# A change to a kernel

A Trainium2 kernel in Tile for eight cores. Each change is traced through the code before it is run; then its result is given, and at the end why.

## The inputs

From the reference program:

~~~python
kernel_name = 'mk_sandwich_d1_jaxref_r8_e93ccf'
~~~

The reference program's inputs, by name, type and shape, before any split over the cores:

~~~text
L0_attn_hidden_states: bfloat16 [2, 2048, 128]
L0_attn_q_w: bfloat16 [128, 128]
L0_attn_q_b: bfloat16 [128]
L0_attn_k_w: bfloat16 [128, 128]
L0_attn_k_b: bfloat16 [128]
L0_attn_v_w: bfloat16 [128, 128]
L0_attn_v_b: bfloat16 [128]
L0_attn_o_w: bfloat16 [128, 128]
L0_attn_o_b: bfloat16 [128]
L0_ffn_Wqkv: bfloat16 [6, 128, 3072]
L0_ffn_q_scale: bfloat16 [6, 64]
L0_ffn_k_scale: bfloat16 [6, 64]
L0_ffn_Wo: bfloat16 [6, 1024, 128]
L0_ffn_ln_g: bfloat16 [6, 128]
L0_ffn_ln_b: bfloat16 [6, 128]
L0_ffn_W1: bfloat16 [6, 128, 682]
L0_ffn_b1: bfloat16 [6, 682]
L0_ffn_W2: bfloat16 [6, 341, 128]
L0_ffn_b2: bfloat16 [6, 128]
~~~

## The kernel

This version passes the check below.

~~~python
import numpy as np
import ml_dtypes
import concourse.bass as bass
from contextlib import ExitStack
from concourse import mybir
from concourse.ap import AP
F32 = mybir.dt.float32
BF = mybir.dt.bfloat16
AF = mybir.ActivationFunctionType
OP = mybir.AluOpType
AX = mybir.AxisListType
NT = 768
NA = 832
DEPTH = 6
SYNC = mybir.DependencyInfo(mybir.DependencyClass.Sync, mybir.DependencyReason.DATA)
NOSYNC = mybir.DependencyInfo(mybir.DependencyClass.NoSync, mybir.DependencyReason.DATA)
NEG = -1e30
def input_shard_spec():
    return {}
def _bf(a):
    return np.ascontiguousarray(a).astype(ml_dtypes.bfloat16)
def _rot_tables():
    half = np.arange(0, 64, 2, dtype=np.float64)
    inv_freq = 1.0 / 10000.0 ** (half / 64)
    base = (half + 0.4 * 64) / (1.4 * 64)
    def mat(pos, sign):
        fr = pos * inv_freq
        sc = base ** (sign * pos / 16.0)
        c = np.cos(fr) * sc
        s = np.sin(fr) * sc
        m = np.zeros((128, 128))
        for h in range(2):
            o = 64 * h
            for d in range(32):
                m[o + d, o + d] = c[d]
                m[o + d + 32, o + d + 32] = c[d]
                m[o + d + 32, o + d] = -s[d]
                m[o + d, o + d + 32] = s[d]
        return m
    tq = np.stack([mat(p, 1.0) for p in range(64)], axis=1)
    tk = np.stack([mat(p, -1.0) for p in range(-32, 64)], axis=1)
    return _bf(tq), _bf(tk)
def _consts():
    kk = np.arange(128)[:, None]
    r64 = np.arange(64)[None, :]
    mA = np.where((kk >= r64) & (kk <= r64 + 64), 0.0, NEG)
    kb = (np.arange(128) % 64)[:, None]
    r32 = np.arange(32)[None, :]
    mB = np.where((kb >= r32) & (kb <= r32 + 32), 0.0, NEG)
    maskA = np.tile(mA, (1, 8))
    maskB = np.tile(mB, (1, 16))
    ident = np.eye(128)
    onesm = np.full((128, 128), 1.0 / 128)
    hm = np.zeros((128, 16))
    for h in range(16):
        hm[8 * h : 8 * h + 8, h] = 1.0
    return _bf(np.concatenate([maskA, maskB, ident, onesm, hm], axis=1))
def _valids():
    v = np.ones((8, 128, 32), np.float32)
    for c in range(8):
        vl = 0.0 if c % 4 == 0 else 1.0
        vr = 0.0 if c % 4 == 3 else 1.0
        v[c, :, 0] = vl
        v[c, :, 1] = vr
        for m in range(12):
            for p in range(128):
                a = 64 * m + p
                v[c, p, 2 + m] = vl if a < 288 else (vr if a >= 800 else 1.0)
        for f in range(1, 12):
            for p in range(128):
                s = 64 * f - 32 + 32 * (p // 64) + (p % 64)
                v[c, p, 14 + f] = vl if s < 256 else 1.0
    return v
def trace(tasks):
    free = dict.fromkeys(("pe", "act", "dve", "pool", "sp"), 0.0)
    room = dict(qkx=2, ko=2, v=2, oT=2, A=2)
    freed = {k: 0.0 for k in room}
    done_at = {}
    live = []
    waiting = list(enumerate(tasks))
    while waiting or live:
        for it in list(waiting):
            idx, (key, deps, space, fn, args) = it
            if all(d in done_at for d in deps):
                waiting.remove(it)
                live.append(dict(t=max([space] + [done_at[d] for d in deps]), idx=idx, g=fn(*args), key=key, step=None))
        best = None
        for z in live:
            if z["step"] is None:
                try:
                    z["step"] = next(z["g"])
                    if z["step"][0] not in ("acq", "rel"):
                        z["step"] = ("run",) + z["step"]
                except StopIteration:
                    z["step"] = ("end",)
            k = z["step"]
            if k[0] == "acq":
                if room[k[1]] == 0:
                    continue
                st = max(z["t"], freed[k[1]])
            elif k[0] == "run":
                st = max([z["t"]] + [free[e] for e in k[2]])
            else:
                st = z["t"]
            if best is None or (st, z["idx"]) < best[0]:
                best = ((st, z["idx"]), z)
        (st, _), z = best
        k = z["step"]
        z["step"] = None
        if k[0] == "end":
            live.remove(z)
            done_at[z["key"]] = z["t"]
        elif k[0] == "acq":
            room[k[1]] -= 1
            z["t"] = st
        elif k[0] == "rel":
            room[k[1]] += 1
            freed[k[1]] = z["t"]
        else:
            for e, d in k[2].items():
                free[e] = max(free[e], st) + d
            z["t"] = st + k[1]
    return done_at
def kernel(tc, ins, outs):
    nc = tc.nc
    out = outs[0]
    tq_np, tk_np = _rot_tables()
    c_np = _consts()
    d_tq = nc.inline_tensor(tq_np, name="rot_q")
    d_tk = nc.inline_tensor(tk_np, name="rot_k")
    d_c = nc.inline_tensor(c_np, name="cst_bf")
    d_v = nc.inline_tensor(_valids(), name="cst_valid")
    d_id = nc.inline_tensor(np.eye(128).astype(np.float32), name="cst_idf")
    x_flat = ins["L0_attn_hidden_states"][:, :, :].flatten_outer_dims()
    pid = nc.partition_id()
    own = pid * 512
    left = ((pid + 7) % 8) * 512
    right = ((pid + 1) % 8) * 512
    with ExitStack() as es:
        cp = es.enter_context(tc.tile_pool(name="cst", bufs=1))
        lw = es.enter_context(tc.tile_pool(name="lw", bufs=2))
        wp = es.enter_context(tc.tile_pool(name="work", bufs=2))
        pq = es.enter_context(tc.tile_pool(name="psQ", bufs=2, space=bass.MemoryType.PSUM))
        pr = es.enter_context(tc.tile_pool(name="psR", bufs=2, space=bass.MemoryType.PSUM))
        po = es.enter_context(tc.tile_pool(name="psO", bufs=3, space=bass.MemoryType.PSUM))
        pm = es.enter_context(tc.tile_pool(name="psM", bufs=1, space=bass.MemoryType.PSUM))
        dp = es.enter_context(tc.tile_pool(name="dram", bufs=3, space=bass.MemoryType.DRAM))
        blk = tc.block(schedule_with_timeline_sim=True)
        blk.__enter__()
        nc.scalar.preload_act_table_set("natural_log_exp_and_others")
        xr = cp.tile([128, 6, 128], BF, name="xr")
        vt = cp.tile([128, 32], F32, name="vt")
        cb = cp.tile([128, 512 + 512 + 128 + 128 + 16], BF, name="cb")
        idf = cp.tile([128, 128], F32, name="idf")
        vob = cp.tile([128, 2, 128], BF, name="vob")
        pr1 = cp.tile([32, 128], BF, name="pr1")
        pr2 = cp.tile([36, 128], BF, name="pr2")
        qkb = cp.tile([128, 2, DEPTH, 64], BF, name="qkb")
        tq = cp.tile([128, 64, 128], BF, name="tq")
        tk = cp.tile([128, 96, 128], BF, name="tk")
        chunks = [(0, 128), (128, 128), (256, 85), (341, 128), (469, 128), (597, 85)]
        nc.gpsimd.memset(pr2[:], 0.0)
        hT = QT = KT = waT = lwA = xa = wa = None
        def load_a():
            nonlocal hT, QT, KT, waT, lwA, xa, wa
            lwA = lw.tile([128, 3072], BF, tag="wqkv", name="lwA")
            hT = lwA[:, 0:NA]
            QT = lwA[:, NA : 2 * NA]
            KT = lwA[:, 2 * NA : 3 * NA]
            waT = lwA[:, 3 * NA : 3 * NA + 512].rearrange("p (a b) -> p a b", b=128)
            xa = lw.tile([128, 7, 128], BF, tag="wo", name="xa")
            wa = wp.tile([128, 4, 128], BF, tag="ge", name="wa")
            nc.sync.dma_start(out=xa[:, 0:2, :], in_=x_flat[bass.ds(left + 224, 256), :].rearrange("(i p) d -> p i d", p=128))
            nc.sync.dma_start(out=xa[0:32, 2, :], in_=x_flat[bass.ds(left + 480, 32), :])
            nc.sync.dma_start(out=xa[32:128, 2, :], in_=x_flat[bass.ds(own, 96), :])
            nc.sync.dma_start(out=xa[:, 3:6, :], in_=x_flat[bass.ds(own + 96, 384), :].rearrange("(i p) d -> p i d", p=128))
            nc.sync.dma_start(out=xa[0:32, 6, :], in_=x_flat[bass.ds(own + 480, 32), :])
            nc.sync.dma_start(out=xa[32:64, 6, :], in_=x_flat[bass.ds(right, 32), :])
        def load_wa():
            for i, k in enumerate(("q_w", "k_w", "v_w", "o_w")):
                nc.scalar.dma_start(out=wa[:, i, :], in_=ins["L0_attn_" + k][:, :])
        load_a()
        nc.scalar.dma_start(out=cb[:], in_=d_c[:, :])
        load_wa()
        nc.scalar.dma_start(out=vt[:], in_=d_v[bass.ds(pid, 1), :, :].rearrange("o p f -> (o p) f"))
        r = 30
        for k in ("q_b", "k_b"):
            nc.gpsimd.dma_start(out=pr1[r : r + 1, :], in_=ins["L0_attn_" + k][:].unsqueeze(0))
            r += 1
        for i, k in enumerate(("v_b", "o_b")):
            nc.gpsimd.dma_start(out=vob[:, i, :], in_=ins["L0_attn_" + k][:].unsqueeze(0).broadcast_to([128, 128]))
        r = 0
        for k in ("ln_g", "ln_b", "b2"):
            nc.sync.dma_start(out=pr1[r : r + 6, :], in_=ins["L0_ffn_" + k][:, :])
            r += 6
        for k in ("q_scale", "k_scale"):
            for h in range(2):
                nc.sync.dma_start(out=pr1[r : r + 6, 64 * h : 64 * h + 64], in_=ins["L0_ffn_" + k][:, :])
            r += 6
        nc.sync.dma_start(out=xr[:, 0:2, :], in_=x_flat[bass.ds(left + 256, 256), :].rearrange("(i p) d -> p i d", p=128))
        nc.sync.dma_start(out=xr[:, 2:6, :], in_=x_flat[bass.ds(own, 512), :].rearrange("(i p) d -> p i d", p=128))
        nc.sync.dma_start(out=idf[:], in_=d_id[:, :])
        for i, k in enumerate(("q_scale", "k_scale")):
            nc.sync.dma_start(
                out=qkb[:, i, :, :].rearrange("p l d -> p (l d)"),
                in_=ins["L0_ffn_" + k][:, :].rearrange("l d -> (l d)").unsqueeze(0).broadcast_to([128, 384]),
            )
        for i, (c0, cn) in enumerate(chunks):
            nc.sync.dma_start(out=pr2[6 * i : 6 * i + 6, 0:cn], in_=ins["L0_ffn_b1"][:, c0 : c0 + cn])
        maskA = cb[:, 0:512]
        maskB = cb[:, 512:1024]
        ident = cb[:, 1024:1152]
        onesm = cb[:, 1152:1280]
        hm = cb[:, 1280:1296]
        wqkv, wo, w1, w2 = [], [], [], []
        def load_weights(l):
            eng = nc.sync
            t = lw.tile([128, 3072], BF, tag="wqkv", name=f"wqkv{l}")
            eng.dma_start(out=t[:], in_=ins["L0_ffn_Wqkv"][l, :, :])
            wqkv.append(t)
            t = lw.tile([128, 8, 128], BF, tag="wo", name=f"wo{l}")
            eng.dma_start(out=t[:], in_=ins["L0_ffn_Wo"][l, :, :].rearrange("(c p) o -> p c o", p=128))
            wo.append(t)
            t = lw.tile([128, 682], BF, tag="w1", name=f"w1{l}")
            eng.dma_start(out=t[:], in_=ins["L0_ffn_W1"][l, :, :])
            w1.append(t)
            t = lw.tile([128, 3, 128], BF, tag="w2", name=f"w2{l}")
            eng.dma_start(out=t[:, 0:2, :], in_=ins["L0_ffn_W2"][l, 0:256, :].rearrange("(c p) o -> p c o", p=128))
            eng.dma_start(out=t[0:85, 2, :], in_=ins["L0_ffn_W2"][l, 256:341, :])
            w2.append(t)
        eps5 = cp.tile([128, 1], F32, name="eps5")
        nc.vector.memset(eps5[:], 1e-5)
        def inputs_a():
            mvA = wp.tile([128, 7, 2], F32, name="mvA", bufs=1)
            rsA = wp.tile([128, 7], F32, name="rsA", bufs=1)
            nc.vector.memset(mvA[:], 1.0)
            for i in range(7):
                n = 128 if i < 6 else 64
                st = wp.tile([128, 6], F32, tag="bst", name="bst", bufs=4)
                nc.vector.bn_stats(st[0:n], xa[0:n, i, :])
                nc.vector.bn_aggr(mvA[0:n, i, :], st[0:n])
            nc.scalar.activation(rsA[:], mvA[:, :, 1], AF.Ln, bias=eps5[:, 0:1])
            nc.scalar.activation(rsA[:], rsA[:], AF.Exp, scale=-0.5)
            for i in range(7):
                n = 128 if i < 6 else 64
                h = wp.tile([128, 128], BF, tag="onA", name="h")
                nc.vector.tensor_scalar(h[0:n, :], xa[0:n, i, :], mvA[0:n, i, 0:1], rsA[0:n, i : i + 1], OP.subtract, OP.mult)
                tp = pq.tile([128, 1024], BF, tag="q", name="tp")
                nc.tensor.transpose(tp[:, 0:n], h[0:n, :], ident[0:n, 0:n])
                nc.scalar.copy(hT[:, 128 * i : 128 * i + n], tp[:, 0:n])
            tpw = pr.tile([128, 1024], BF, tag="r", name="tpw")
            for i in range(4):
                nc.tensor.transpose(tpw[:, 128 * i : 128 * i + 128], wa[:, i, :], ident)
            nc.vector.tensor_copy(lwA[:, 3 * NA : 3 * NA + 512], tpw[:, 0:512])
        inputs_a()
        pr1x = cp.tile([32, 128], BF, name="pr1x")
        nc.vector.tensor_copy(pr1x[:], pr1[:])
        tp1 = pm.tile([128, 1024], BF, tag="m", name="tp1")
        nc.tensor.transpose(tp1[:, 0:32], pr1x[:], ident[0:32, 0:32])
        par1 = cp.tile([128, 32], F32, name="par1")
        nc.vector.tensor_copy(par1[:], tp1[:, 0:32])
        def project_a():
            for j in range(2):
                sl = slice(416 * j, 416 * j + 416)
                pj = pr.tile([128, 512], F32, tag="r", name="pj")
                nc.tensor.matmul(pj[:, 0:416], waT[:, 0, :], hT[:, sl])
                nc.vector.tensor_scalar(QT[:, sl], pj[:, 0:416], par1[:, 30:31], 1.0 / np.sqrt(8.0), OP.add, OP.mult)
                pk = po.tile([128, 512], F32, tag="o", name="pk")
                nc.tensor.matmul(pk[:, 0:416], waT[:, 1, :], hT[:, sl])
                nc.scalar.activation(KT[:, sl], pk[:, 0:416], AF.Identity, bias=par1[:, 31:32])
            nc.vector.tensor_scalar(KT[:, 0:288], KT[:, 0:288], vt[:, 0:1], None, OP.mult)
            nc.vector.tensor_scalar(KT[:, 800:832], KT[:, 800:832], vt[:, 1:2], None, OP.mult)
        project_a()
        nc.gpsimd.tensor_copy(tk[:, 0, 0:1], hT[:, 0:1])
        nc.gpsimd.tensor_copy(tq[:, 0, 0:1], hT[:, 0:1])
        load_weights(0)
        nc.sync.dma_start(out=tk[:], in_=d_tk[:, :, :])
        nc.sync.dma_start(out=tq[:], in_=d_tq[:, :, :])
        def late_params():
            pr2x = wp.tile([36, 128], BF, tag="onA", name="pr2x")
            nc.vector.tensor_copy(pr2x[:], pr2[:])
            nc.tensor.transpose(tp1[:, 64:100], pr2x[:], ident[0:36, 0:36])
            nc.vector.tensor_copy(par2[:], tp1[:, 64:100])
            nc.vector.tensor_copy(lnb_bf[:], par1[:, 6:12])
            nc.vector.tensor_tensor(qk_t[:], par1[:, 18:30], par1[:, 18:30], OP.mult)
            nc.vector.tensor_scalar(qk_t[:], qk_t[:], 1e-12, 2e-6, OP.is_lt, OP.mult)
            nc.vector.tensor_tensor(qk_fix[:], par1[:, 18:30], qk_t[:], OP.add)
            nc.vector.tensor_tensor(qk_t[:], qk_fix[:], qk_fix[:], OP.mult)
            nc.vector.reciprocal(iqk2[:], qk_t[:])
            nc.gpsimd.memset(wss[:], 0.0)
            for i in range(4):
                for h in range(2):
                    nc.gpsimd.tensor_copy(wss[64 * h : 64 * h + 64, :, i, 2 * i + h], iqk2[64 * h : 64 * h + 64, 6 * (i // 2) : 6 * (i // 2) + 6])
            qkt = wp.tile([128, 768], BF, tag="ge", name="qkt")
            qkf = qkb[:].rearrange("p a l d -> p (a l d)")
            nc.gpsimd.tensor_tensor(qkt[:], qkf, qkf, OP.mult)
            nc.gpsimd.tensor_scalar(qkt[:], qkt[:], 1e-12, 2e-6, OP.is_lt, OP.mult)
            nc.gpsimd.tensor_tensor(qkf, qkf, qkt[:], OP.add)
        par2 = cp.tile([128, 36], F32, name="par2")
        lnb_bf = cp.tile([128, 6], BF, name="lnb_bf")
        qk_fix = cp.tile([128, 12], F32, name="qk_fix")
        qk_t = cp.tile([128, 12], F32, name="qk_t")
        iqk2 = cp.tile([128, 12], F32, name="iqk2")
        wss = cp.tile([128, DEPTH, 4, 32], BF, name="wss")
        rdall = cp.tile([128, 672], F32, name="rdall")
        nc.gpsimd.memset(rdall[:], 1.0)
        def ln_tok(src, dst, n):
            st = wp.tile([128, 6], F32, tag="bst", name="bst", bufs=4)
            mv = wp.tile([128, 2], F32, tag="bmv", name="bmv", bufs=4)
            nc.vector.bn_stats(st[0:n], src)
            nc.vector.bn_aggr(mv[0:n], st[0:n])
            rs = wp.tile([128, 1], F32, tag="rs", name="rs", bufs=4)
            nc.scalar.activation(rs[0:n], mv[0:n, 1:2], AF.Ln, bias=eps5[0:n, 0:1])
            nc.scalar.activation(rs[0:n], rs[0:n], AF.Exp, scale=-0.5)
            nc.vector.tensor_scalar(dst, src, mv[0:n, 0:1], rs[0:n, 0:1], OP.subtract, OP.mult)
        x1 = cp.tile([128, 6, 128], F32, name="x1")
        zT = cp.tile([128, NT], F32, name="zT")
        xsA = cp.tile([128, NT + 1], BF, name="xs0")
        nc.gpsimd.memset(xsA[64:128, 0:1], 0.0)
        def skew(dst, src, a, b):
            nc.gpsimd.tensor_copy(dst[0:64, a:b], src[0:64, a:b])
            nc.gpsimd.tensor_copy(dst[64:128, a + 1 : b + 1], src[64:128, a:b])
            if a < 256 <= b:
                nc.vector.tensor_scalar(dst[64:128, 256:257], dst[64:128, 256:257], vt[64:128, 0:1], None, OP.mult)
        def softmax_rows(s3, n, g, k):
            mx = wp.tile([128, 8], F32, tag="rd", name="mx", bufs=4)
            nc.vector.tensor_reduce(mx[0:n, 0:g], s3, AX.X, OP.max)
            sm = wp.tile([128, 512], F32, tag="on", name="sm")
            sm3 = sm[0:n, 0 : g * k].rearrange("p (h k) -> p h k", k=k)
            nc.vector.tensor_tensor(sm3, s3, mx[0:n, 0:g].unsqueeze(2).broadcast_to([n, g, k]), OP.subtract)
            pn = wp.tile([128, 512], BF, tag="ge", name="pn")
            nc.scalar.activation(pn[0:n, 0 : g * k], sm[0:n, 0 : g * k], AF.Exp, scale=1.0 if k == 128 else 8.0)
            return pn
        def tile_a(t, safe=False):
            yield "acq", "A"
            oA = po.tile([128, 16, 9], F32, tag="o", name="oA")
            for u in range(2):
                m = 2 * t + u
                QX = wp.tile([128, 16, 64], BF, tag="on", name="QX")
                (nc.vector if u else nc.gpsimd).tensor_tensor(
                    QX[:],
                    QT[:, 32 + 64 * m : 96 + 64 * m].unsqueeze(1).broadcast_to([128, 16, 64]),
                    hm.unsqueeze(2).broadcast_to([128, 16, 64]),
                    OP.mult,
                )
                pv = pq.tile([128, 512], F32, tag="q", name="pv")
                nc.tensor.matmul(pv[:, 0:128], hT[:, 64 * m : 64 * m + 128], waT[:, 2, :])
                va = wp.tile([128, 16, 9], BF, tag="va", name="va", bufs=3)
                nc.gpsimd.memset(va[:, :, 8:9], 1.0)
                nc.vector.tensor_tensor(
                    va[:, :, 0:8], pv[:, 0:128].rearrange("p (h d) -> p h d", d=8), vob[:, 0, :].rearrange("p (h d) -> p h d", d=8), OP.add
                )
                if m < 5 or m == 11:
                    nc.vector.tensor_scalar(va[:, :, 0:8], va[:, :, 0:8], vt[:, 2 + m : 3 + m], None, OP.mult)
                yield 0.8, dict(dve=0.9, pool=0.9, pe=0.1)
                pT = wp.tile([128, 16, 64], BF, tag="pT", name="pTa", bufs=4)
                for k in range(4 if safe else 0):
                    s = pr.tile([128, 512], F32, tag="r", name="ss_a")
                    s3 = s[0:64].rearrange("p (h k) -> p h k", k=128)
                    nc.tensor.matmul(s3, maskA[:, 0:64], ident.unsqueeze(1).broadcast_to([128, 4, 128]), start=True, stop=False, skip_group_check=True)
                    for hh in range(4):
                        nc.tensor.matmul(s3[:, hh, :], QX[:, 4 * k + hh, :], KT[:, 64 * m : 64 * m + 128], start=False, stop=True, skip_group_check=True)
                    pn = softmax_rows(s3, 64, 4, 128)
                    tq_ = po.tile([128, 1024], BF, tag="o", name="tpa")
                    for hh in range(4):
                        nc.tensor.transpose(tq_[:, 64 * hh : 64 * hh + 64], pn[0:64, 128 * hh : 128 * hh + 128], ident[0:64, 0:64])
                    nc.vector.tensor_copy(pT[:, 4 * k : 4 * k + 4, :].rearrange("p h q -> p (h q)"), tq_[:, 0:256])
                for k in range(0 if safe else 2):
                    s = pr.tile([128, 512], F32, tag="r", name="s")
                    nc.tensor.matmul(s[:], ident, maskA, start=True, stop=False)
                    nc.tensor.matmul(
                        s[:], KT[:, 64 * m : 64 * m + 128], QX[:, 8 * k : 8 * k + 8, :].rearrange("p h q -> p (h q)"), start=False, stop=True
                    )
                    nc.scalar.activation(pT[:, 8 * k : 8 * k + 8, :].rearrange("p h q -> p (h q)"), s[:], AF.Exp)
                yield 1.6, dict(pe=0.9, act=1.0)
                for h in range(16):
                    nc.tensor.matmul(oA[64 * u : 64 * u + 64, h, :], pT[:, h, :], va[:, h, :], start=(h == 0), stop=(h == 15), skip_group_check=True)
                yield 0.6, dict(pe=0.5)
            if safe:
                rd = wp.tile([128, 16], F32, tag="rdA", name="rdA")
                rd = rd[:, :]
            else:
                rd = rdall[:, 192 + 16 * t : 208 + 16 * t]
            nc.vector.reciprocal(rd, oA[:, :, 8])
            with tc.high_priority():
                on = wp.tile([128, 16, 8], BF, tag="onA", name="onA")
                nc.vector.tensor_tensor(on[:], oA[:, :, 0:8], rd.unsqueeze(2).broadcast_to([128, 16, 8]), OP.mult)
            yield "rel", "A"
            yield 0.8, dict(dve=0.4)
            with tc.high_priority():
                tp = pm.tile([128, 1024], BF, tag="m", name="tp")
                nc.tensor.transpose(tp[:, 0:128], on[:].rearrange("p h d -> p (h d)"), ident)
                aT = wp.tile([128, 128], BF, tag="aT", name="aT")
                nc.scalar.copy(aT[:], tp[:, 0:128])
            yield 0.7, dict(pe=0.1, act=0.2)
            with tc.high_priority():
                py = pm.tile([128, 512], F32, tag="m", name="py")
                nc.tensor.matmul(py[:, 0:128], aT[:], waT[:, 3, :])
                yo = wp.tile([128, 128], F32, tag="yo", name="yo")
                nc.vector.tensor_tensor(yo[:], py[:, 0:128], vob[:, 1, :], OP.add)
            yield 0.7, dict(pe=0.1, dve=0.2)
            with tc.high_priority():
                yn = wp.tile([128, 128], F32, tag="yn", name="yn")
                ln_tok(yo[:], yn[:], 128)
                nc.vector.tensor_tensor(x1[:, t, :], yn[:], xr[:, t, :], OP.add)
            yield 2.2, dict(act=0.3, dve=0.8)
            with tc.high_priority():
                z = wp.tile([128, 128], F32, tag="yo", name="z")
                ln_tok(x1[:, t, :], z[:], 128)
            yield 2.0, dict(act=0.3, dve=0.6)
            with tc.high_priority():
                pz = pm.tile([128, 512], F32, tag="m", name="pz")
                nc.tensor.transpose(pz[:, 0:128], z[:], idf[:])
                nc.vector.tensor_copy(zT[:, 128 * t : 128 * t + 128], pz[:, 0:128])
                skew(xsA, zT, 128 * t, 128 * t + 128)
            yield 1.5, dict(pe=0.2, dve=0.2, pool=0.5)
        x = zT
        layers = [dict() for _ in range(DEPTH + 1)]
        layers[0]["xs"] = xsA
        starts = [1, 1, 2, 2, 3, 3]
        def layer_prep(l):
            f0 = starts[l]
            for i in (1, 0):
                wv = wqkv[l][:, 1024 * i : 1024 * i + 1024].rearrange("p (h d) -> p h d", d=64)
                nc.gpsimd.tensor_tensor(wv, wv, qkb[:, i, l, :].unsqueeze(1).broadcast_to([128, 16, 64]), OP.mult)
            pb = pm.tile([128, 512], F32, tag="m", name="pb")
            for i, (c0, cn) in enumerate(chunks):
                nc.tensor.matmul(pb[0:cn, i : i + 1], w1[l][:, c0 : c0 + cn], lnb_bf[:, l : l + 1], start=True, stop=True, skip_group_check=True)
            b1e = wp.tile([128, 6], F32, tag="b1e", name="b1e")
            p2v = par2[:].rearrange("p (c l) -> p c l", l=6)
            for cs, cn in ((slice(0, 2), 128), (slice(3, 5), 128), (slice(2, 3), 85), (slice(5, 6), 85)):
                nc.vector.tensor_tensor(b1e[0:cn, cs], pb[0:cn, cs], p2v[0:cn, cs, l], OP.add)
            layers[l]["wqkf"] = wqkv[l]
            layers[l]["b1e"] = b1e
        def layer_tiles(l):
            f0 = starts[l]
            xsF = wp.tile([128, NT + 1], BF, tag="xsF", name="xsF")
            nc.gpsimd.memset(xsF[64:128, 64 * f0 : 64 * f0 + 1], 0.0)
            layers[l]["xsF"] = xsF
            if l < DEPTH - 1:
                xsN = wp.tile([128, NT + 1], BF, tag="xsA", name="xsA")
                nc.gpsimd.memset(xsN[:, 0 : 64 * f0], 0.0)
                nc.gpsimd.memset(xsN[64:128, 64 * f0 : 64 * f0 + 1], 0.0)
                layers[l + 1]["xs"] = xsN
        def block(l, bi, fa, fb, safe=False):
            if bi == 0:
                layer_tiles(l)
            L = layers[l]
            xsA, xsF, wqkf, b1e = L["xs"], L["xsF"], L["wqkf"], L["b1e"]
            F = fb - fa
            n = 64 * F
            a = 64 * fa
            nk = n + 32
            J = (F + 1) // 2
            u = F / 4.0
            yield "acq", "qkx"
            qkx = wp.tile([128, 16, 288], BF, tag="qkx", name="qkx")
            sqs = {}
            for c in (8, 9, 10, 11, 12, 13, 14, 15, 4, 5, 6, 7, 0, 1, 2, 3):
                p = pq.tile([128, 512], F32, tag="q", name="pqk")
                k0 = 0 if c >= 8 else 32
                nc.tensor.matmul(p[:, k0:nk], wqkf[:, 128 * c : 128 * c + 128], xsA[:, a - 32 + k0 : a + n])
                nc.scalar.copy(qkx[:, c, k0:nk], p[:, k0:nk])
                if c % 4 == 3:
                    i = c // 4
                    sq = wp.tile([128, 4, 288], BF, tag="sq", name="sq", bufs=3)
                    sqs[i] = sq
                    eng = nc.gpsimd if i in (2, 1) else nc.vector
                    yield 0.0, dict(pool=4 * nk * 2.17e-3) if i in (2, 1) else dict(dve=4 * nk * 0.52e-3 + 0.07)
                    eng.tensor_tensor(sq[:, :, k0:nk], qkx[:, 4 * i : 4 * i + 4, k0:nk], qkx[:, 4 * i : 4 * i + 4, k0:nk], OP.mult)
                yield 0.06 + 0.00083 * nk, dict(pe=nk / 2400, act=0.06 + 0.00083 * nk)
            yield 1.0, {}
            ss = pq.tile([128, 512], F32, tag="q", name="ss")
            for k, i in enumerate((2, 3, 1, 0)):
                k0 = 0 if i >= 2 else 32
                for g in range(4):
                    nc.tensor.matmul(
                        ss[32 * g : 32 * g + 32, k0:nk], wss[:, l, i, :], sqs[i][:, g, k0:nk], start=(k == 0), stop=(k == 3), tile_position=(0, 32 * g)
                    )
            lns = wp.tile([128, 288], F32, tag="lns", name="lns")
            nc.vector.tensor_scalar(lns[:, 0:nk], ss[:, 0:nk], 1e-24, None, OP.max)
            nc.scalar.activation(lns[:, 0:nk], lns[:, 0:nk], AF.Ln)
            rin = wp.tile([128, 288], BF, tag="rin", name="rin")
            nc.scalar.activation(rin[:, 0:nk], lns[:, 0:nk], AF.Exp, scale=-0.5)
            rd_d = dp.tile([128, 288], BF, tag="rd_d", name="rd_d")
            nc.sync.dma_start(out=rd_d[:, 0:nk], in_=rin[:, 0:nk])
            rb = wp.tile([128, 16, 288], BF, tag="rb", name="rb")
            rdv = rd_d[:, 0:nk].rearrange("(g j) n -> j g n", j=32)
            for i in (2, 3, 0, 1):
                for h in range(2):
                    nc.sync.dma_start(
                        out=rb[64 * h : 64 * h + 64, 4 * i : 4 * i + 4, (0 if i >= 2 else 32) : nk],
                        in_=rdv[2 * i + h : 2 * i + h + 1, :, (0 if i >= 2 else 32) : nk].broadcast_to([64, 4, nk - (0 if i >= 2 else 32)]),
                    )
            yield 2.2, dict(pe=0.002 * nk, dve=0.3, act=0.7, sp=4.0)
            yield "acq", "v"
            t_dma = 6.0
            v1, v0 = [], []
            if bi == 0:
                vx = wp.tile([32, 16, 65], BF, tag="vx", name="vx", bufs=1)
                for k in range(2):
                    p = pq.tile([128, 512], F32, tag="q", name="pv0")
                    nc.tensor.matmul(p[0:32, :], xsA[:, a - 32 : a], wqkv[l][:, 2048 + 512 * k : 2560 + 512 * k])
                    nc.scalar.activation(vx[:, 8 * k : 8 * k + 8, 0:64], p[0:32].rearrange("p (h d) -> p h d", d=64), AF.Copy, scale=vt[0:32, 0:1])
                nc.vector.tensor_scalar(vx[:, :, 64:65], vt[0:32, 0:1].unsqueeze(1).broadcast_to([32, 16, 1]), 1e-30, None, OP.max)
                prev = vx[:, :, :]
                yield 1.2, dict(pe=0.43, act=1.15)
                t_dma -= 1.2
            else:
                prev = L["vprev"]
            for j in range(J):
                tn = min(128, n - 128 * j)
                v = wp.tile([128, 16, 65], BF, tag="v1", name="v1", bufs=5)
                for k in range(2):
                    p = pq.tile([128, 512], F32, tag="q", name="pvv")
                    nc.tensor.matmul(p[0:tn, :], xsA[:, a + 128 * j : a + 128 * j + tn], wqkv[l][:, 2048 + 512 * k : 2560 + 512 * k])
                    pv3 = p[0:tn].rearrange("p (h d) -> p h d", d=64)
                    if fa < 4:
                        nc.scalar.activation(v[0:tn, 8 * k : 8 * k + 8, 0:64], pv3, AF.Copy, scale=vt[0:tn, 0:1])
                    else:
                        nc.scalar.copy(v[0:tn, 8 * k : 8 * k + 8, 0:64], pv3)
                if fa < 4:
                    nc.vector.tensor_scalar(v[0:tn, :, 64:65], vt[0:tn, 0:1].unsqueeze(1).broadcast_to([tn, 16, 1]), 1e-30, None, OP.max)
                else:
                    nc.gpsimd.memset(v[0:tn, :, 64:65], 1.0)
                w = wp.tile([128, 16, 65], BF, tag="v0", name="v0", bufs=4)
                nc.sync.dma_start(out=w[0:32], in_=prev)
                nc.sync.dma_start(out=w[32:tn], in_=v[0 : tn - 32])
                prev = v[tn - 32 : tn, :, :]
                v1.append(v)
                v0.append(w)
                yield 1.2, dict(pe=0.43, act=1.15, pool=1.1)
                t_dma -= 1.2
            if bi == 0:
                lo = (n - 32) % 128
                nc.gpsimd.tensor_scalar(v[lo : lo + 32, :, 64:65], vt[lo : lo + 32, 0:1].unsqueeze(1).broadcast_to([32, 16, 1]), 1.0, None, OP.mult)
            L["vprev"] = prev
            yield max(t_dma, 0.0), {}
            yield "acq", "ko"
            qo = wp.tile([128, 8, F, 64], BF, tag="qo", name="qo")
            ko = wp.tile([128, 8, F, 96], BF, tag="ko", name="ko")
            per = min(512 // (8 * F), 16)
            for tab, cbase, pos0, cnt, dst in ((tk, 8, -32, 96, ko), (tq, 0, 0, 64, qo)):
                for r0 in range(0, cnt, per):
                    kk = min(per, cnt - r0)
                    p = pr.tile([128, 512], F32, tag="r", name="prot")
                    for r in range(kk):
                        pos = 32 + pos0 + r0 + r
                        nc.tensor.matmul(
                            p[:, 8 * F * r : 8 * F * r + 8 * F].rearrange("p (c f) -> p c f", f=F),
                            tab[:, r0 + r, :],
                            qkx[:, cbase : cbase + 8, pos : pos + 64 * (F - 1) + 1 : 64],
                            start=(r == 0),
                            stop=True,
                            skip_group_check=True,
                        )
                    rv = rb[:, cbase : cbase + 8, 32 + pos0 + r0 : 32 + pos0 + r0 + kk]
                    rv = AP(rv.tensor, rv.offset, [rv.ap[0], rv.ap[1], (64, F), rv.ap[2]])
                    nc.vector.tensor_tensor(
                        dst[:, :, :, r0 : r0 + kk], p[:, 0 : 8 * F * kk].rearrange("p (r c f) -> p c f r", c=8, f=F), rv, OP.mult
                    )
                    yield 0.08 + 0.0085 * kk * F, dict(pe=kk * 0.027, dve=0.08 + 0.0083 * kk * F)
            yield "rel", "qkx"
            yield 0.7, {}
            pts = []
            for j in range(J if safe else 0):
                pT = wp.tile([128, 2, 512], BF, tag="pT", name="pT", bufs=4)
                nf = min(2, F - 2 * j)
                for e in range(2):
                    s = pr.tile([128, 512], F32, tag="r", name="ss_b")
                    s3 = s[:].rearrange("p (c k) -> p c k", k=64)
                    nc.tensor.matmul(s3, maskB[0:64, 0:128], ident[0:64, 0:64].unsqueeze(1).broadcast_to([64, 8, 64]), start=True, stop=False, skip_group_check=True)
                    for c in range(8):
                        for fi in range(nf):
                            for par in range(2):
                                r = 64 * fi + 32 * par
                                nc.tensor.matmul(
                                    s3[r : r + 32, c, :],
                                    qo[64 * e : 64 * e + 64, c, 2 * j + fi, 32 * par : 32 * par + 32],
                                    ko[64 * e : 64 * e + 64, c, 2 * j + fi, 32 * par : 32 * par + 64],
                                    start=False,
                                    stop=True,
                                    skip_group_check=True,
                                )
                    if fa == 4 and j == 0:
                        nc.vector.tensor_scalar(s3[0:32, :, 0:32], s3[0:32, :, 0:32], vneg[0:32, 0:1], None, OP.add)
                    pn = softmax_rows(s3, 128, 8, 64)
                    tq_ = po.tile([128, 1024], BF, tag="o", name="tpb")
                    for c in range(8):
                        nc.tensor.transpose(tq_[0:64, 128 * c : 128 * c + 128], pn[:, 64 * c : 64 * c + 64], ident)
                    for fi in range(nf):
                        for par in range(2):
                            nc.vector.tensor_copy(
                                pT[64 * fi : 64 * fi + 64, e, 256 * par : 256 * par + 256].rearrange("p (c q) -> p c q", q=32),
                                tq_[0:64].rearrange("p (c g q) -> p g c q", c=8, q=32)[:, 2 * fi + par],
                            )
                pts.append(pT)
                yield 1.5
            for j in range(0 if safe else J):
                sp = [pr.tile([128, 512], F32, tag="r", name=f"s{e}") for e in range(2)]
                with tc.high_priority():
                    for e in range(2):
                        for fi in range(2):
                            h = slice(64 * e, 64 * e + 64)
                            nc.tensor.matmul(sp[e][64 * fi : 64 * fi + 64, :], ident[h, h], maskB[h, :], start=True, stop=False, skip_group_check=True)
                    for c in range(8):
                        for par in range(2):
                            for fi in range(min(2, F - 2 * j)):
                                for e in range(2):
                                    nc.tensor.matmul(
                                        sp[e][64 * fi : 64 * fi + 64, 256 * par + 32 * c : 256 * par + 32 * c + 32],
                                        ko[64 * e : 64 * e + 64, c, 2 * j + fi, 32 * par : 32 * par + 64],
                                        qo[64 * e : 64 * e + 64, c, 2 * j + fi, 32 * par : 32 * par + 32],
                                        start=False,
                                        stop=True,
                                        skip_group_check=True,
                                    )
                pT = wp.tile([128, 2, 512], BF, tag="pT", name="pT", bufs=4)
                for e in range(2):
                    nc.scalar.activation(pT[:, e, :], sp[e][:], AF.Exp, scale=8.0)
                pts.append(pT)
                yield 1.8, dict(pe=1.75, act=1.0)
            yield "rel", "ko"
            yield 0.8, {}
            yield "acq", "oT"
            oTs = []
            for fi in range(min(2, F)):
                Jf = (F - fi + 1) // 2
                np_ = 64 * Jf
                on = wp.tile([128, 16, 64], BF, tag="on", name="on")
                for h0, hn in ((0, 7), (7, 7), (14, 2)):
                    o = po.tile([128, 512], F32, tag="o", name="o")
                    ov = o[:, 0 : 65 * hn].rearrange("p (h d) -> p h d", d=65)
                    for hh in range(hn):
                        h = h0 + hh
                        for j in range(Jf):
                            for par in range(2):
                                r = 32 * (2 * j + par)
                                nc.tensor.matmul(
                                    ov[r : r + 32, hh, :],
                                    pts[j][64 * fi : 64 * fi + 64, h % 2, 256 * par + 32 * (h // 2) : 256 * par + 32 * (h // 2) + 32],
                                    (v1 if par else v0)[j][64 * fi : 64 * fi + 64, h, :],
                                    start=(hh == 0),
                                    stop=True,
                                    skip_group_check=True,
                                )
                    if safe:
                        rd = wp.tile([128, 8], F32, tag="rd", name="rd", bufs=4)
                        nc.vector.tensor_scalar(rd[0:np_, 0:hn], ov[0:np_, :, 64], 1e-37, None, OP.max)
                        nc.vector.reciprocal(rd[0:np_, 0:hn], rd[0:np_, 0:hn])
                    else:
                        rc = (32 * l if bi == 0 else 288 + 64 * l + 32 * (bi - 1)) + 16 * fi + h0
                        rd = rdall[:, rc : rc + hn]
                        nc.vector.reciprocal(rd[0:np_, 0:hn], ov[0:np_, :, 64])
                    nc.vector.tensor_tensor(
                        on[0:np_, h0 : h0 + hn, :], ov[0:np_, :, 0:64], rd[0:np_, 0:hn].unsqueeze(2).broadcast_to([np_, hn, 64]), OP.mult
                    )
                    yield 0.09 * hn + 0.02, dict(pe=hn * Jf * 0.04, dve=0.09 * hn + 0.02)
                oT = wp.tile([128, 8, 128], BF, tag="oT", name="oT", bufs=2)
                oTs.append(oT)
                if safe:
                    tp = pm.tile([128, 1024], BF, tag="m", name="tp")
                    for c in range(8):
                        nc.tensor.transpose(
                            tp[:, 128 * c : 128 * c + np_], on[0:np_, 2 * c : 2 * c + 2, :].rearrange("p h d -> p (h d)"), ident[0:np_, 0:np_]
                        )
                    nc.scalar.copy(oT[:, :, 0:np_], tp[:].rearrange("p (c t) -> p c t", c=8)[:, :, 0:np_])
                else:
                    nc.sync.dma_start_transpose(out=oT[:, :, 0:np_], in_=on[0:np_].rearrange("p h d -> p (h d)"))
                yield 0.6, dict(sp=0.5)
            yield "rel", "v"
            yield 1.0, {}
            with tc.high_priority():
                py = pm.tile([128, 512], F32, tag="m", name="py")
                for fi in range(min(2, F)):
                    Jf = (F - fi + 1) // 2
                    for c in range(8):
                        nc.tensor.matmul(
                            py[:, 0 : 128 * J].rearrange("p (j f r) -> p f j r", f=2, r=64)[:, fi, 0:Jf, :],
                            wo[l][:, c, :],
                            oTs[fi][:, c, 0 : 64 * Jf].rearrange("p (j r) -> p j r", r=64),
                            start=(c == 0 and fi == 0),
                            stop=(c == 7),
                            skip_group_check=True,
                        )
                nc.vector.tensor_tensor(xsF[0:64, a : a + n], py[0:64, 0:n], x[0:64, a : a + n], OP.add)
                nc.vector.tensor_tensor(xsF[64:128, a + 1 : a + n + 1], py[64:128, 0:n], x[64:128, a : a + n], OP.add)
                if a < 256 <= a + n:
                    nc.vector.tensor_scalar(xsF[64:128, 256:257], xsF[64:128, 256:257], vt[64:128, 0:1], None, OP.mult)
                nc.vector.tensor_tensor(x[:, a : a + n], py[:, 0:n], x[:, a : a + n], OP.add)
            yield "rel", "oT"
            yield 2.4, dict(pe=n / 300, dve=0.35, pool=0.7)
            with tc.high_priority():
                pmu = pm.tile([128, 512], F32, tag="m", name="pmu")
                nc.tensor.matmul(pmu[:, 0:n], onesm, xsF[:, a : a + n])
                xc = wp.tile([128, 256], BF, tag="xc", name="xc")
                nc.vector.tensor_tensor(xc[:, 0:n], xsF[:, a : a + n], pmu[:, 0:n], OP.subtract)
                x2 = wp.tile([128, 256], BF, tag="x2", name="x2")
                nc.vector.tensor_tensor(x2[:, 0:n], xc[:, 0:n], xc[:, 0:n], OP.mult)
            yield 1.6, dict(pe=0.1, dve=0.3, pool=0.6)
            with tc.high_priority():
                nc.tensor.matmul(pmu[:, 256 : 256 + n], onesm, x2[:, 0:n])
                lv = wp.tile([128, 256], F32, tag="lv", name="lv", bufs=1)
                nc.scalar.activation(lv[:, 0:n], pmu[:, 256 : 256 + n], AF.Ln, bias=eps5[:, 0:1])
                rsd = wp.tile([128, 256], BF, tag="rsd", name="rsd")
                nc.scalar.activation(rsd[:, 0:n], lv[:, 0:n], AF.Exp, scale=-0.5)
                xn = wp.tile([128, 256], BF, tag="xn", name="xn")
                nc.vector.scalar_tensor_tensor(xn[:, 0:n], xc[:, 0:n], par1[:, l : l + 1], rsd[:, 0:n], OP.mult, OP.mult)
            yield 1.9, dict(pe=0.1, act=0.7, dve=0.4)
            with tc.high_priority():
                hs = wp.tile([128, 3, 256], BF, tag="hs", name="hs")
                pg = po.tile([128, 512], F32, tag="o", name="pg")
                p3 = po.tile([128, 512], F32, tag="o", name="p3")
                pgv = [pg[:, 0:n], pg[:, 256 : 256 + n], p3[:, 0:n]]
                mm = None
                for i in range(3):
                    cn = chunks[i][1]
                    mm = nc.tensor.matmul(pgv[i][0:cn], w1[l][:, chunks[3 + i][0] : chunks[3 + i][0] + cn], xn[:, 0:n], start=True, stop=True)
                ge = wp.tile([128, 3, 256], BF, tag="ge", name="ge")
                gl = []
                gl.append(nc.scalar.activation(ge[0:128, 0, 0:n], pgv[0], AF.Gelu, bias=b1e[:, 3:4]))
            with tc.high_priority():
                with tc.high_priority():
                    for i in (1, 2):
                        cn = chunks[i][1]
                        gl.append(nc.scalar.activation(ge[0:cn, i, 0:n], pgv[i][0:cn], AF.Gelu, bias=b1e[0:cn, 3 + i : 4 + i]))
                        tc.add_manual_dep(gl[i].ins, gl[i - 1].ins.name, NOSYNC, reason="gelu run")
                for i in range(2):
                    tc.add_manual_dep(gl[i].ins, mm.ins.name, SYNC, reason="gelu run")
                with tc.high_priority(), tc.issue_after(gl[2].ins):
                    nc.scalar.preload_act_table_set("natural_log_exp_and_others")
                nc.tensor.matmul(p3[0:85, 256 : 256 + n], w1[l][:, 256:341], xn[:, 0:n], start=True, stop=True)
                pa = po.tile([128, 512], F32, tag="o", name="pa")
                pav = [pa[:, 0:n], pa[:, 256 : 256 + n], p3[:, 256 : 256 + n]]
                for i in range(2):
                    nc.tensor.matmul(pav[i], w1[l][:, chunks[i][0] : chunks[i][0] + 128], xn[:, 0:n], start=True, stop=True)
                for i in (2, 0, 1):
                    cn = chunks[i][1]
                    nc.vector.scalar_tensor_tensor(hs[0:cn, i, 0:n], pav[i][0:cn], b1e[0:cn, i : i + 1], ge[0:cn, i, 0:n], OP.add, OP.mult)
            yield 3.6, dict(pe=0.65, act=3.6, dve=1.2)
            with tc.high_priority():
                p2 = pm.tile([128, 512], F32, tag="m", name="p2")
                for i in range(3):
                    cn = chunks[i][1]
                    nc.tensor.matmul(p2[:, 0:n], w2[l][0:cn, i, :], hs[0:cn, i, 0:n], start=(i == 0), stop=(i == 2))
                if l < DEPTH - 1:
                    xsN = layers[l + 1]["xs"]
                    nc.vector.scalar_tensor_tensor(xsN[0:64, a : a + n], p2[0:64, 0:n], par1[0:64, 12 + l : 13 + l], x[0:64, a : a + n], OP.add, OP.add)
                    nc.vector.scalar_tensor_tensor(xsN[64:128, a + 1 : a + n + 1], p2[64:128, 0:n], par1[64:128, 12 + l : 13 + l], x[64:128, a : a + n], OP.add, OP.add)
                    if a < 256 <= a + n:
                        nc.vector.tensor_scalar(xsN[64:128, 256:257], xsN[64:128, 256:257], vt[64:128, 0:1], None, OP.mult)
                nc.vector.scalar_tensor_tensor(x[:, a : a + n], p2[:, 0:n], par1[:, 12 + l : 13 + l], x[:, a : a + n], OP.add, OP.add)
            yield 1.7, dict(pe=0.33, dve=0.4, pool=0.7)
        mine = cp.tile([128, 4, 128], BF, name="mine")
        x1r = cp.tile([128, 4, 128], F32, name="x1r")
        def relayout_x1():
            d = dp.tile([512, 128], F32, tag="x1_d", name="x1_d", bufs=1)
            nc.sync.dma_start(out=d[:, :].rearrange("(t p) d -> p t d", p=128), in_=x1[:, 2:6, :])
            nc.sync.dma_start(out=x1r[:], in_=d[:, :].rearrange("(p t) d -> p t d", t=4))
        def final():
            pz = pq.tile([128, 512], F32, tag="q", name="pz")
            mv = wp.tile([128, 4, 2], F32, tag="bmv4", name="mv4", bufs=1)
            for t in range(4):
                nc.tensor.transpose(pz[:, 128 * t : 128 * t + 128], x[:, 256 + t : 768 : 4], idf[:])
            for t in range(4):
                st = wp.tile([128, 6], F32, tag="bst", name="bst", bufs=4)
                nc.vector.bn_stats(st[:], pz[:, 128 * t : 128 * t + 128])
                nc.vector.bn_aggr(mv[:, t, :], st[:])
            rs = wp.tile([128, 4], F32, tag="rs4", name="rs4", bufs=1)
            nc.scalar.activation(rs[:], mv[:, :, 1], AF.Ln, bias=eps5[:, 0:1])
            nc.scalar.activation(rs[:], rs[:], AF.Exp, scale=-0.5)
            for t in range(4):
                zn = wp.tile([128, 128], F32, tag="yn", name="zn")
                nc.vector.tensor_scalar(zn[:], pz[:, 128 * t : 128 * t + 128], mv[:, t, 0:1], rs[:, t : t + 1], OP.subtract, OP.mult)
                (nc.gpsimd if t == 1 else nc.vector).tensor_tensor(mine[:, t, :], zn[:], x1r[:, t, :], OP.add)
            yield 5.0, {}
        okb = cp.tile([128, 2], BF, name="okb")
        okm = cp.tile([128, 1], BF, name="okm")
        ones1 = cp.tile([128, 1], BF, name="ones1")
        oki = cp.tile([1, 1], mybir.dt.int32, name="oki")
        vneg = cp.tile([128, 1], F32, name="vneg")
        vinv = cp.tile([128, 1], F32, name="vinv")
        nc.gpsimd.memset(ones1[:], 1.0)
        nc.gpsimd.tensor_scalar(vneg[:], vt[:, 0:1], 1.0, 1e30, OP.subtract, OP.mult)
        nc.gpsimd.tensor_scalar(vinv[:], vt[:, 0:1], -1.0, 1.0, OP.mult, OP.add)
        def guard(part):
            a, b = ((0, 608), (608, 672))[part]
            if part == 0:
                nc.gpsimd.tensor_scalar(rdall[:, 0:192], rdall[:, 0:192], vt[:, 0:1], None, OP.mult)
                nc.gpsimd.tensor_scalar(rdall[:, 0:192], rdall[:, 0:192], vinv[:, 0:1], None, OP.add)
            ok1 = wp.tile([128, 608], F32, tag="sq", name="ok1", bufs=3)
            nc.vector.tensor_scalar(ok1[:, 0 : b - a], rdall[:, a:b], 1e-20, None, OP.is_ge)
            nc.vector.scalar_tensor_tensor(ok1[:, 0 : b - a], rdall[:, a:b], 1e20, ok1[:, 0 : b - a], OP.is_le, OP.mult)
            nc.vector.tensor_reduce(okb[:, part : part + 1], ok1[:, 0 : b - a], AX.X, OP.min)
            yield 0.3, dict(dve=0.3)
            if part == 1:
                nc.vector.tensor_tensor(okm[:], okb[:, 0:1], okb[:, 1:2], OP.mult)
                pf = pq.tile([128, 512], F32, tag="q", name="pf")
                nc.tensor.matmul(pf[0:1, 0:1], okm[:], ones1[:], start=True, stop=True)
                nc.vector.tensor_copy(oki[:], pf[0:1, 0:1])
                yield 0.3, {}
        def prep(l):
            if l == 0:
                late_params()
            else:
                load_weights(l)
            layer_prep(l)
            if l == 2:
                relayout_x1()
            yield 3.0, dict(pool=7.0)
        tasks = []
        for t in range(6):
            tasks.append((("A", t), [], 0.0, tile_a, (t,)))
            if t == 0:
                tasks.append((("prep", 0), [], 0.0, prep, (0,)))
            if t % 2 == 1:
                bi = t // 2
                fa, fb = ((1, 4), (4, 8), (8, 12))[bi]
                tasks.append((("B", 0, bi), [("A", t - 1), ("A", t), ("prep", 0)], 0.0, block, (0, bi, fa, fb)))
        for l in range(1, DEPTH):
            fr = [(starts[l], 4), (4, 8), (8, 12)]
            for bi, (fa, fb) in enumerate(fr):
                deps = [("B", l - 1, bi), ("prep", l)] + ([("B", l - 1, bi - 1)] if bi else [])
                tasks.append((("B", l, bi), deps, 0.0, block, (l, bi, fa, fb)))
        out_tasks = []
        for tk_ in tasks:
            out_tasks.append(tk_)
            if tk_[0][0] == "B" and tk_[0][2] == 2 and tk_[0][1] < DEPTH - 1:
                l = tk_[0][1]
                pre = [("B", l - 1, 2)] if l else [("A", 5)]
                out_tasks.append((("prep", l + 1), pre, 0.0, prep, (l + 1,)))
        out_tasks.append((("G", 0), [("B", DEPTH - 1, 0), ("B", DEPTH - 2, 2)], 0.0, guard, (0,)))
        out_tasks.append((("G", 1), [("B", DEPTH - 1, 1), ("B", DEPTH - 1, 2)], 0.0, guard, (1,)))
        out_tasks.append((("F", 0), [("B", DEPTH - 1, 1), ("B", DEPTH - 1, 2)], 0.0, final, ()))
        trace(out_tasks)
        blk.__exit__(None, None, None)
        okv = nc.values_load(oki[0:1, 0:1], min_val=0, max_val=128)
        with tc.If(okv < 128, preferred_fallthrough_block=False):
            def run(g):
                for _ in g:
                    pass
            load_a()
            load_wa()
            inputs_a()
            project_a()
            for t in range(6):
                run(tile_a(t, True))
            relayout_x1()
            for ws in (wqkv, wo, w1, w2):
                ws.clear()
            for l in range(DEPTH):
                load_weights(l)
                layer_prep(l)
                for bi, (fa, fb) in enumerate(((starts[l], 4), (4, 8), (8, 12))):
                    run(block(l, bi, fa, fb, True))
            run(final())
        every = wp.tile([128, 8, 512], BF, tag="rb", name="every")
        with tc.collective(replica_groups=[list(range(8))], shared_outs=[every[:]], sems=1) as cc:
            (recv,) = cc.sems
            cc.remote_dma_broadcast_einops(every[:], mine[:].rearrange("p t d -> p (t d)"), remote_sem=recv, repeat="R p f -> S p R f")
            cc.wait_inc(recv, 16, acquire=[every[:]])
        nc.sync.dma_start(
            out=out[:, :, :].flatten_outer_dims().rearrange("(r p t) d -> p r (t d)", t=4, p=128),
            in_=every[:],
        )
~~~

## The check

Each version is built for the chip and then run in the instruction-level simulator with its race detector on. The run must end, and the outputs must be finite and agree with the reference within bounds. A version can fail by a data race, a semaphore race, a deadlock, NaN or inf, wrong values, a read of memory that it has not written, or a refusal by the build. The simulator fills memory that was never written with NaN and refuses most reads of bytes that still belong to an earlier tile. Tile gives a tile its slot at its first write; tiles of one tag take their slots in the order in which the code first writes them, while other ready work may be reordered; a deadlock over slots is found when the kernel is built.

## Change 1, to the kernel above

~~~diff
--- before.py
+++ after.py
@@ -467,16 +467,18 @@
                     sqs[i] = sq
                     eng = nc.gpsimd if i in (2, 1) else nc.vector
                     yield 0.0, dict(pool=4 * nk * 2.17e-3) if i in (2, 1) else dict(dve=4 * nk * 0.52e-3 + 0.07)
-                    eng.tensor_tensor(sq[:, :, k0:nk], qkx[:, 4 * i : 4 * i + 4, k0:nk], qkx[:, 4 * i : 4 * i + 4, k0:nk], OP.mult)
+                    sq_last = eng.tensor_tensor(sq[:, :, k0:nk], qkx[:, 4 * i : 4 * i + 4, k0:nk], qkx[:, 4 * i : 4 * i + 4, k0:nk], OP.mult)
                 yield 0.06 + 0.00083 * nk, dict(pe=nk / 2400, act=0.06 + 0.00083 * nk)
             yield 1.0, {}
             ss = pq.tile([128, 512], F32, tag="q", name="ss")
-            for k, i in enumerate((2, 3, 1, 0)):
+            for k, i in enumerate((3, 2, 0, 1)):
                 k0 = 0 if i >= 2 else 32
                 for g in range(4):
-                    nc.tensor.matmul(
+                    mm = nc.tensor.matmul(
                         ss[32 * g : 32 * g + 32, k0:nk], wss[:, l, i, :], sqs[i][:, g, k0:nk], start=(k == 0), stop=(k == 3), tile_position=(0, 32 * g)
                     )
+                    if k == 0:
+                        tc.add_manual_dep(mm.ins, sq_last.ins.name, SYNC, reason="run")
             lns = wp.tile([128, 288], F32, tag="lns", name="lns")
             nc.vector.tensor_scalar(lns[:, 0:nk], ss[:, 0:nk], 1e-24, None, OP.max)
             nc.scalar.activation(lns[:, 0:nk], lns[:, 0:nk], AF.Ln)
~~~

### Trace

1. Hunk by hunk.
 - `sq_last = eng.tensor_tensor(...)`: keeps the handle of each square. No operand changes. Pool tag `sq`, `bufs=3`.
 - `enumerate((3, 2, 0, 1))`: the order in which the four `sqs[i]` enter the accumulation in `ss` (pool `psQ`, tag `q`).
 - `mm = ...` and `tc.add_manual_dep(mm.ins, sq_last.ins.name, SYNC, ...)` for `k == 0`: four new edges, one for each `g`.

2. Which square is `sq_last`? The `c` loop runs 8..15, then 4..7, then 0..3, and squares at `c % 4 == 3`. So c=11 gives i=2 (gpsimd), c=15 gives i=3 (vector), c=7 gives i=1 (gpsimd), and c=3 gives i=0 (vector). The name is rebound each time, so at the `ss` loop it is the square of i=0. The name is local to `block` and bound before use in every call.

3. Does the new order spoil the accumulation? Take l=0, bi=0: F=3, n=192, nk=224.
 - k=0 is i=3 with k0=0, `start=True`, columns 0:224.
 - k=1 is i=2, also k0=0.
 - k=2 and k=3 are i=0 and i=1 with columns 32:224, and `stop` falls on i=1.
 
 The opening matmul still covers every column. Each `g` writes partitions 32g to 32g+31, its own quadrant; by the Trainium skill's PSUM page the opening flag clears bits per bank and quadrant written, so the four groups do not clear each other. Rows are selected by `wss[:, l, i, :]`, indexed by i and not by k, so the sums are unchanged. For bi=1, F=4, n=256, nk=288, with the same shape of result. Values are fine here.

4. Which way does the manual edge point? The kernel's own uses are `tc.add_manual_dep(gl[i].ins, gl[i - 1].ins.name, NOSYNC...)` and `tc.add_manual_dep(gl[i].ins, mm.ins.name, SYNC...)`: the first argument is the later instruction and the second the one it waits for. So the matmuls with k=0 (i=3) wait for the vector square that writes `sqs[0]`. Tensor engine waiting on vector engine is a legal edge. The variable `mm` here does not disturb the later one: `mm = None` rebinds it before the gelu section.

5. Can the i=0 square run before any `ss` matmul? It is the first write of the fourth `sq` tile of the block, and the tag has `bufs=3`. The first writes run in code order: i=2, i=3, i=1, i=0. When i=0 comes up, the three preceding tiles of the tag are i=2, i=3 and i=1 of this same block. Suppose every earlier block's tiles are free: these three take all three slots. The fourth can start only when one of them is released.

6. Who releases them? Each `sqs[i]` has only one kind of reader, `nc.tensor.matmul(ss[...], wss[...], sqs[i][:, g, k0:nk], ...)`.
 - i=3 is read at k=0, which now waits for the i=0 square.
 - i=2 is read at k=1. It writes `ss[32g:32g+32, 0:nk]`, the same bytes as the `start=True` matmul of k=0, so it is ordered behind k=0.
 - i=1 is read at k=3, with i=0 at k=2 before it, over columns 32:nk of the same bytes, again behind k=0.
 
 So every possible release lies behind k=0.

7. The cycle, for the first block: square i=0 waits for a `sq` slot; any slot waits for a matmul at or behind k=0; k=0 waits for square i=0. Could another block interleaved by `trace` free a slot? Tiles of one tag are first written in code order, and whatever other blocks hold, i=2, i=3 and i=1 each occupy a slot before i=0. Three slots are thus held whatever the timing. `ok1` shares the tag but is only written in `guard`, near the end.

8. Would the new order alone stall? Without the edge, k=0 needs only i=3, and its completion frees that slot for i=0, so k=2 can follow. The added edge is what closes the cycle. It occurs in every block, including bi=1 and bi=2, and again in the `safe` path.

9. Remaining places. `lns` reads `ss` as before, and `rin` and `rd_d` follow from `lns` as before. No shape, space or dtype changes, so no other fault stands in front.

10. Weighing: the slot cycle is certain on every schedule and is met while the kernel is built, in the first `block` traced. No value is ever computed. The forecast is a deadlock over the `sq` slots.

Verdict before the run: it deadlocks (chance of passing: 3 in 100).

### Result

The version deadlocked.

~~~text
concourse.bass_interp.DeadlockException: Deadlock detected!
Tile xsF_4232 (needed by I-4233, InstMemset from kernel.py::438) is waiting for a slot of tag 'xsF' (without tag= or offset=, a tile's tag is its name) of pool 'work' (bufs=2); all of that tag's slots are held by xsF_2212, xsF_818.
Tile xsA_4234 (needed by I-4235, InstMemset from kernel.py::442) is waiting for a slot of tag 'xsA' (without tag= or offset=, a tile's tag is its name) of pool 'work' (bufs=2); all of that tag's slots are held by xsA_2214, xsA_820.
Tile wo2_3173 (needed by I-3174, InstDMACopy from kernel.py::222) is waiting for a slot of tag 'wo' of pool 'lw' (bufs=2); all of that tag's slots are held by wo0_267, wo1_1438.
Tile w12_3175 (needed by I-3176, InstDMACopy from kernel.py::225) is waiting for a slot of tag 'w1' of pool 'lw' (bufs=2); all of that tag's slots are held by w10_269, w11_1440.
Tile w22_3177 (needed by I-3178, InstDMACopy from kernel.py::228) is waiting for a slot of tag 'w2' of pool 'lw' (bufs=2); all of that tag's slots are held by w20_271, w21_1442.
Tile prot_1148 (needed by I-1149, InstMatmult from kernel.py::551) is waiting for a slot of tag 'r' of pool 'psR' (bufs=2); all of that tag's slots are held by prot_1108, prot_1126.
Tile wqkv2_3171 (needed by I-3172, InstDMACopy from kernel.py::219) is waiting for a slot of tag 'wqkv' of pool 'lw' (bufs=2); all of that tag's slots are held by wqkv0_265, wqkv1_1436.
Tile sq_952 (needed by I-953, InstTensorTensor from kernel.py::470) is waiting for a slot of tag 'sq' (without tag= or offset=, a tile's tag is its name) of pool 'work' (bufs=3); all of that tag's slots are held by sq_846, sq_873, sq_896.
If the tiles on a line above must be live at the same time, raise bufs= for their tag or give some of them another tag.
Core 0, ins I-955, InstMatmult from kernel.py::477 deadlocked waiting for instruction I-953, InstTensorTensor from kernel.py::470 to complete in instruction I-955
[cut]
~~~

## Trying a fix

Step 7 found this cycle. Its i=0 square is I-953, lacking a slot for sq_952; sq_846, sq_873 and sq_896 hold all three. The matmul is I-955, waiting for I-953. The four squares need room together; a larger `bufs` would cost SBUF, a `rb` slot has it.

~~~diff
--- before.py
+++ after.py
@@ -456,4 +456,5 @@
             yield "acq", "qkx"
             qkx = wp.tile([128, 16, 288], BF, tag="qkx", name="qkx")
+            sq = wp.tile([128, 16, 288], BF, tag="rb", name="sq")
             sqs = {}
             for c in (8, 9, 10, 11, 12, 13, 14, 15, 4, 5, 6, 7, 0, 1, 2, 3):
@@ -464,9 +465,8 @@
                 if c % 4 == 3:
                     i = c // 4
-                    sq = wp.tile([128, 4, 288], BF, tag="sq", name="sq", bufs=3)
-                    sqs[i] = sq
+                    sqs[i] = sq[:, 4 * i : 4 * i + 4, :]
                     eng = nc.gpsimd if i in (2, 1) else nc.vector
                     yield 0.0, dict(pool=4 * nk * 2.17e-3) if i in (2, 1) else dict(dve=4 * nk * 0.52e-3 + 0.07)
-                    sq_last = eng.tensor_tensor(sq[:, :, k0:nk], qkx[:, 4 * i : 4 * i + 4, k0:nk], qkx[:, 4 * i : 4 * i + 4, k0:nk], OP.mult)
+                    sq_last = eng.tensor_tensor(sqs[i][:, :, k0:nk], qkx[:, 4 * i : 4 * i + 4, k0:nk], qkx[:, 4 * i : 4 * i + 4, k0:nk], OP.mult)
                 yield 0.06 + 0.00083 * nk, dict(pe=nk / 2400, act=0.06 + 0.00083 * nk)
             yield 1.0, {}
~~~

All four squares now share one tile, so none waits for a matmul behind the new edge. No space is added. The new risk is pressure on the two `rb` slots: a block's squares die at its `ss` matmuls before its `rb` is written, and `room` admits two blocks between `acq` and `rel` of `qkx`, so at most two such tiles live at once. Order and edge stay. A pass is likely. Chance of passing: 90 in 100.

The patched version passed the check.

The run confirms that the squares, the new order and the edge can stand together once one `rb` tile holds all four squares. It does not test the new order alone, and the patched version was not run on a chip. The patch cures the fault. The sentence that no square waits for a matmul behind the new edge holds only within one block: a later block's squares may wait for an earlier block's `ss` matmuls to free a slot, but those do not wait for the later squares. The patch gives up room for overlap: a block's squares now compete with `rb` for two slots. Tag `sq` now serves only `ok1`, so its `bufs=3` could be lowered.

## Why change 1 failed

The deciding rule comes from the way Tile gives out slots: a tile gets its slot at its first write and holds it until its last access, read or write, is done, so a wait placed on the readers must not lead back to a write that needs a slot of the same tag, unless a slot is free or comes free without that wait. Before the change, k=0 read the i=2 square and waited for no later square, so its completion could free a slot for the fourth.

On a chip. The build stops while the instructions are being ordered, so no program exists and nothing reaches a chip.

The trace in hindsight. Steps 5 to 7 decided it, and they hold: four `sq` tiles against `bufs=3`, every release at or behind k=0, and k=0 behind the i=0 square. The failing run bears out the direction of the manual edge, which step 4 read from the kernel's own uses, and the claim that three slots are held when i=0 comes up. The patched version keeps order and edge and passes, so neither is a fault once the four squares need only one slot between them. Step 8, on the new order without the edge, was not run, nor was a deadlock in the `safe` path.

To carry over. When an added edge makes a reader of a tag's tile wait for a later writer of the same tag, count the tiles first written up to that writer against `bufs`; where they exceed it, check that enough slots are released without passing the new edge.
